# A change to a kernel

A Trainium2 kernel in raw Bass. Each change is traced through the code before it is run; then its result is given, and at the end why.

## The inputs

From the reference program:

~~~python
kernel_name = 'mk_cond_resid_d1_seqx_r2_f48a25'
_drawn_inputs = setup_inputs
def setup_inputs(seed: int=0):
    np.random.seed(seed)
    _w = jnp.asarray
    def _rec_inputs():
        import jax
        import jax.numpy as jnp
        _rk = jax.random.key(seed)
        x = -7.109e-05 + 0.9999 * jax.random.normal(jax.random.fold_in(_rk, 1), (128, 128, 512), jnp.float32)
        _lenS = 128 - jax.random.randint(jax.random.fold_in(_rk, 7), (128,), 0, max(1, 128 // 4) + 1, jnp.int32)
        _lenS2 = 128 - jax.random.randint(jax.random.fold_in(_rk, 8), (128,), 0, max(1, 128 // 4) + 1, jnp.int32)
        itok_B_0_8 = jax.random.randint(jax.random.fold_in(_rk, 11), (128,), 0, 9, jnp.int32)
        return (x, itok_B_0_8)
    x, itok_B_0_8 = _rec_inputs()
    def _L0_cond_setup():
        import jax, jax.numpy as jnp
        import numpy as np
        LN_EPS = 1e-05
        key = jax.random.key(seed)
        ks = jax.random.split(key, 8)
        B, S, H, A, L = (32, 1024, 512, 128, 10)
        return {'hidden_states': jax.random.normal(ks[0], (B, S, H), dtype=jnp.float32), 'language_ids': jax.random.randint(ks[1], (B,), 0, L, dtype=jnp.int64), 'W1': jax.random.normal(ks[2], (L, H, A), dtype=jnp.float32) * (1.0 / np.sqrt(H)), 'b1': jnp.zeros((L, A), dtype=jnp.float32), 'W2': jax.random.normal(ks[3], (L, A, H), dtype=jnp.float32) * (1.0 / np.sqrt(A)), 'b2': jnp.zeros((L, H), dtype=jnp.float32), 'gamma': jnp.ones((L, H), dtype=jnp.float32), 'beta': jnp.zeros((L, H), dtype=jnp.float32)}
    _L0_cond_all = _L0_cond_setup()
    _L0_cond_in = {k: v for k, v in _L0_cond_all.items() if k in ('W1', 'b1', 'W2', 'b2', 'gamma', 'beta')}
    del _L0_cond_all
    return {'x': x, 'itok_B_0_8': itok_B_0_8, 'L0_cond_W1': _L0_cond_in['W1'], 'L0_cond_b1': _L0_cond_in['b1'], 'L0_cond_W2': _L0_cond_in['W2'], 'L0_cond_b2': _L0_cond_in['b2'], 'L0_cond_gamma': _L0_cond_in['gamma'], 'L0_cond_beta': _L0_cond_in['beta']}
def setup_inputs(seed=0):
    import zlib
    import numpy as np
    out = dict(_drawn_inputs(seed))
    spreads = {'L0_cond_b1': (0.0, 0.1),
     'L0_cond_b2': (0.0, 0.1),
     'L0_cond_gamma': (1.0, 0.2),
     'L0_cond_beta': (0.0, 0.1)}
    factors = {}
    for name, (base, spread) in spreads.items():
        noise = np.random.default_rng([zlib.crc32(name.encode()), seed]).standard_normal(out[name].shape)
        drawn = base * np.exp(spread * noise) if base else spread * noise
        out[name] = jnp.asarray(drawn.astype(out[name].dtype))
    for name, factor in factors.items():
        out[name] = (out[name] * factor).astype(out[name].dtype)
    return out
~~~

## The kernel

This version passes the check below.

~~~python
from contextlib import ExitStack
import concourse.bass as bass
from concourse import mybir
F32 = mybir.dt.float32
F32R = mybir.dt.float32r
BF16 = mybir.dt.bfloat16
I32 = mybir.dt.int32
ALU = mybir.AluOpType
ACT = mybir.ActivationFunctionType
LN_EPS = 1e-5
UNROLL = 16
PAIRS = UNROLL // 2
Y_BANKS = 4
LAG = 4
START_LAG = 5
H_SLOTS = 16
H_T_SLOTS = 4
B2_BY_POOL = (1, 5, 9, 13)
B2_LATE = 2
W2_SLOTS = 3
NORM_LAG = 4
def build(nc, x, ids, w1, b1, w2, b2, gamma, beta, out):
    B, S, H = x.shape
    L, _, A = w1.shape
    C = H // 128
    TURNS = B // UNROLL
    W_CHUNKS = 5
    LC = L // W_CHUNKS
    X_AFTER_W2 = (1, 3)
    HIGH_BY_DVE, HIGH_BY_POOL, HIGH_BY_ACT = (0, 2, 3, 4), (1,), ()
    assert S == 128 and A == 128 and H == 512 and B % UNROLL == 0 and TURNS > 2
    x_pairs = x.rearrange("(n b) s h -> s n b h", b=2)
    out_pairs = out.rearrange("(n b) s h -> s n b h", b=2)
    with ExitStack() as ctx:
        def sb(name, shape, dt):
            return ctx.enter_context(nc.sbuf_tensor(name, shape, dt))
        def psum(name, shape, dt):
            return ctx.enter_context(nc.psum_tensor(name, shape, dt))
        def sem(name):
            return ctx.enter_context(nc.semaphore(name))
        w1_all = sb("w1_all", [128, L, C, A], F32)
        w2_stage = sb("w2_stage", [128, W2_SLOTS, LC, H], F32)
        w2_high = sb("w2_high", [128, L, H], F32R)
        w2_low = sb("w2_low", [128, L, H], F32R)
        gamma_all = sb("gamma_all", [128, L, H], F32)
        b2_all = sb("b2_all", [128, L, H], F32)
        x_b2 = sb("x_b2", [128, 2, H], F32)
        beta_all = sb("beta_all", [128, L, H], F32)
        b1_all = sb("b1_all", [128, L], F32)
        rows = sb("rows", [3 * L, H], F32)
        cut = sb("cut", [128, 3, H], BF16)
        parts = sb("parts", [128, H], BF16)
        pick_row = sb("pick_row", [128, 3 * L], BF16)
        pick = sb("pick", [128, 3 * L, 128], BF16)
        identity = sb("identity", [128, 128], F32)
        ids_raw = sb("ids_raw", [1, B], I32)
        ids_fix = sb("ids_fix", [1, 2, B], F32)
        lang_ids = sb("lang_ids", [1, B], I32)
        eps = sb("eps", [128, 1], F32)
        x_io = sb("x_io", [128, UNROLL, H], F32)
        x_T = sb("x_T", [128, 2, C, S], F32)
        h_rows = sb("h_rows", [128, 2, A], F32)
        h_T = sb("h_T", [128, H_T_SLOTS, S], F32)
        h_high = sb("h_high", [128, H_SLOTS, S], F32R)
        h_low = sb("h_low", [128, H_SLOTS, S], F32R)
        squares = cut
        row_sum = sb("row_sum", [128, UNROLL], F32)
        mean = sb("mean", [128, UNROLL], F32)
        sq_sum = sb("sq_sum", [128, UNROLL], F32)
        table_load = sb("table_load", [128, 1], F32)
        std = sb("std", [128, UNROLL], F32)
        rstd = sb("rstd", [128, UNROLL], F32)
        ps_T = [psum(f"ps_T{i}", [128, C, S], F32) for i in range(2)]
        ps_h = psum("ps_h", [128, H], F32)
        ps_hT = psum("ps_hT", [128, H], F32)
        ps_y = [psum(f"ps_y{i}", [128, H], F32) for i in range(Y_BANKS)]
        s_ids = sem("s_ids")
        s_b1 = sem("s_b1")
        s_rows = sem("s_rows")
        s_b2 = sem("s_b2")
        x_b2_ready = sem("x_b2_ready")
        s_w1 = sem("s_w1")
        s_w2 = [sem(f"s_w2_{n}") for n in range(W_CHUNKS)]
        w2_high_ready = [sem(f"w2_high_ready{n}") for n in range(W_CHUNKS)]
        w2_low_ready = sem("w2_low_ready")
        x_loaded = [sem(f"x_loaded{i}") for i in range(PAIRS)]
        ids_step = sem("ids_step")
        ids_ready = sem("ids_ready")
        set_ready = sem("set_ready")
        parts_zero = sem("parts_zero")
        identity_ready = sem("identity_ready")
        pick_step = sem("pick_step")
        pick_ready = sem("pick_ready")
        cut_step = sem("cut_step")
        parts_ready = sem("parts_ready")
        spread = sem("spread")
        spread_act = sem("spread_act")
        spread_dve = sem("spread_dve")
        x_beta_ready = sem("x_beta_ready")
        x_turned = sem("x_turned")
        x_T_ready = sem("x_T_ready")
        h_summed = sem("h_summed")
        h_rows_ready = sem("h_rows_ready")
        h_turned = sem("h_turned")
        h_high_ready = sem("h_high_ready")
        h_T_ready = sem("h_T_ready")
        h_low_ready = sem("h_low_ready")
        adapted = sem("adapted")
        y_ready = sem("y_ready")
        squared = sem("squared")
        scaled = sem("scaled")
        out_ready = sem("out_ready")
        mean_ready = sem("mean_ready")
        std_ready = sem("std_ready")
        rstd_ready = sem("rstd_ready")
        stored = [sem(f"stored{i}") for i in range(PAIRS)]
        block = ctx.enter_context(nc.Block())
        def langs_of(engine, t, n):
            return nc.values_load_multi_w_load_instructions(
                lang_ids[0:1, bass.ds(t, n)], engines=[engine.engine], min_val=0, max_val=L - 1,
                skip_runtime_bounds_check_because="VectorE keeps lang_ids within the tables")[1]
        def seconds_done(j, first, last):
            if j < 0:
                return 0 if first else j - LAG + 1
            if first:
                return max(0, min(j - LAG, (j - START_LAG) * 3 // 2) + 1)
            if last:
                return min(j, j - LAG + 1 + (j + 1) // (UNROLL // (LAG - 1)))
            return j - LAG + 1
        def seconds(j, first, last):
            return range(seconds_done(j - 1, first, last), seconds_done(j, first, last))
        LEFT = B - seconds_done(UNROLL - 1, False, True) - (TURNS - 1) * UNROLL
        LEFT_NORMS = B - seconds_done(UNROLL - 2, False, True) - (TURNS - 1) * UNROLL
        def spread_to(n):
            return (gamma_all if n < L else beta_all)[:, n % L, :]
        def b2_by_pool(j, first):
            return j in B2_BY_POOL[B2_LATE if first else 0:]
        def b2_slot(j):
            return B2_BY_POOL.index(j) % 2
        def b2_count(i, j):
            return i * len(B2_BY_POOL) + B2_BY_POOL.index(j) + 1 - B2_LATE
        def w2_chunk(table, n):
            return table[:, n * LC:(n + 1) * LC, :]
        def of_lang(table, lang):
            return table[:, bass.ds(lang, 1), :].rearrange("p o h -> p (o h)")
        def all_turns(engine, turn):
            turn(0, True, False)
            with engine.Fori(1, TURNS - 1) as i:
                turn(i, False, False)
            turn(TURNS - 1, False, True)
        @block.sync
        def _(sp):
            sp.dma_start(ids_raw[:, :], ids.rearrange("(a b) -> a b", a=1)).then_inc(s_ids, 16)
            for k, table in enumerate((b2, gamma, beta)):
                sp.dma_start(rows[k * L:(k + 1) * L, :], table).then_inc(s_rows, 16)
            def first_x(k):
                sp.dma_start(x_io[:, 2 * k:2 * k + 2, :], x_pairs[:, k, :, :]).then_inc(x_loaded[k], 16)
            def load_w2(n):
                if n >= W2_SLOTS:
                    sp.wait_ge(w2_low_ready, n - W2_SLOTS + 1)
                sp.dma_start(w2_stage[:, n % W2_SLOTS, :, :], w2[n * LC:(n + 1) * LC].rearrange("l a h -> a l h"))\
                    .then_inc(s_w2[n], 16)
            first_x(0)
            for n in range(W_CHUNKS):
                langs = slice(n * LC, (n + 1) * LC)
                sp.dma_start(w1_all[:, langs, :, :], w1[langs].rearrange("l (c p) a -> p l c a", p=128)).then_inc(s_w1, 16)
                if n == 1:
                    sp.wait_ge(parts_zero, 1)
                    for k in range(3):
                        sp.wait_ge(cut_step, 2 * k + 1)
                        sp.dma_start(parts[32 * k:32 * k + 3 * L, :], cut[0:3 * L, k, :]).then_inc(parts_ready, 16)
            first_x(1)
            for n in range(W_CHUNKS):
                load_w2(n)
                if n in X_AFTER_W2:
                    first_x(2 + X_AFTER_W2.index(n))
            for k in range(2 + len(X_AFTER_W2), PAIRS):
                first_x(k)
            sp.dma_start(b2_all[:, :, :], b2.partition_broadcast(128)).then_inc(s_b2, 16)
            def store_pair(i, k):
                sp.wait_ge(out_ready, i * UNROLL + 2 * k + 2)
                sp.dma_start(out_pairs[:, bass.ds(i * PAIRS + k, 1), :, :].rearrange("s o b h -> s (o b) h"),
                             x_io[:, 2 * k:2 * k + 2, :]).then_inc(stored[k], 16)
            def load_pair(i, k):
                sp.wait_ge(stored[k], 16 * i)
                sp.dma_start(x_io[:, 2 * k:2 * k + 2, :],
                             x_pairs[:, bass.ds(i * PAIRS + k, 1), :, :].rearrange("s o b h -> s (o b) h"))\
                    .then_inc(x_loaded[k], 16)
            def turn(i, first, last):
                for k in range(PAIRS):
                    if last and k == PAIRS - 1:
                        for b in range(2):
                            sp.wait_ge(out_ready, B - 1 + b)
                            sp.dma_start(out[B - 2 + b], x_io[:, UNROLL - 2 + b, :]).then_inc(stored[k], 16)
                        continue
                    store_pair(i, k)
                    if k == 0 and not first:
                        load_pair(i, PAIRS - 1)
                    elif k > 0 and not last:
                        load_pair(i + 1, k - 1)
            all_turns(sp, turn)
            for k in range(PAIRS):
                sp.wait_ge(stored[k], 16 * (TURNS + (k == PAIRS - 1)))
        @block.gpsimd
        def _(pool):
            nc.gpsimd.memset(parts[:, :], 0.0).then_inc(parts_zero, 1)
            nc.gpsimd.memset(identity[:, :], 0.0).then_inc(set_ready, 1)
            nc.gpsimd.memset(pick_row[:, :], 0.0).then_inc(set_ready, 1)
            nc.gpsimd.memset(eps[:, :], LN_EPS).then_inc(set_ready, 1)
            pool.wait_ge(set_ready, 3)
            for g in range(3):
                nc.gpsimd.affine_select(out=pick_row[:, :], in_=pick_row[:, :], compare_op=ALU.not_equal, fill=1.0,
                                        base=-32 * g, pattern=[[-1, 3 * L]], channel_multiplier=1).then_inc(pick_step, 1)
                pool.wait_ge(pick_step, g + 1)
            nc.gpsimd.affine_select(out=identity[:, :], in_=identity[:, :], compare_op=ALU.not_equal, fill=1.0,
                                    base=0, pattern=[[-1, 128]], channel_multiplier=1).then_inc(identity_ready, 1)
            def low_h(t, j):
                pool.wait_ge(h_high_ready, t + 1)
                pool.wait_ge(h_T_ready, t + 1)
                nc.gpsimd.tensor_tensor(h_low[:, j % H_SLOTS, :], h_T[:, j % H_T_SLOTS, :],
                                        h_high[:, j % H_SLOTS, :].bitcast(F32), ALU.subtract).then_inc(h_low_ready, 1)
            pool.wait_ge(ids_ready, 1)
            for n in HIGH_BY_POOL:
                pool.wait_ge(s_w2[n], 16)
                nc.gpsimd.tensor_copy(w2_chunk(w2_high, n), w2_stage[:, n % W2_SLOTS, :, :]).then_inc(w2_high_ready[n], 1)
            pool.wait_ge(spread_act, L)
            pool.wait_ge(spread_dve, L)
            def add_beta(t, j, lang):
                pool.wait_ge(y_ready, t + 1)
                nc.gpsimd.tensor_tensor(x_io[:, j, :], x_io[:, j, :], of_lang(beta_all, lang), ALU.add)\
                    .then_inc(x_beta_ready, 1)
            def add_b2(t, j, lang, fresh):
                if not fresh:
                    pool.wait_ge(y_ready, t - 7)
                nc.gpsimd.tensor_tensor(x_b2[:, b2_slot(j), :], x_io[:, j, :], of_lang(b2_all, lang), ALU.add)\
                    .then_inc(x_b2_ready, 1)
            def turn(i, first, last):
                behind = 0 if first else LAG + 1
                langs = langs_of(pool, i * UNROLL - behind, UNROLL - 1 + behind)
                for j in range(UNROLL):
                    t = i * UNROLL + j
                    if not (first and j == 0):
                        low_h(t - 1, (j - 1) % UNROLL)
                    if b2_by_pool(j - 1, first):
                        if first:
                            pool.wait_ge(s_b2, 16)
                        add_b2(t - 1, j - 1, langs[j - 1 + behind], first)
                    for u in seconds(j - 1, first, last):
                        add_beta(i * UNROLL + u, u % UNROLL, langs[u + behind])
            all_turns(pool, turn)
            low_h(B - 1, UNROLL - 1)
            langs = langs_of(pool, B - LEFT_NORMS, LEFT_NORMS)
            for k in range(LEFT_NORMS, 0, -1):
                add_beta(B - k, UNROLL - k, langs[LEFT_NORMS - k])
        @block.scalar
        def _(act):
            act.dma_start(b1_all[:, :], b1.rearrange("l a -> a l"), allow_slow_non_contiguous=True).then_inc(s_b1, 16)
            act.wait_ge(set_ready, 3)
            nc.scalar.activation(table_load[:, :], eps[:, :], ACT.Sqrt, bias=eps[:, 0:1])
            act.wait_ge(pick_step, 3)
            for k in (1, 2, 0):
                nc.scalar.copy(pick[:, k * L:(k + 1) * L, :],
                               pick_row[:, k * L:(k + 1) * L].unsqueeze(2).broadcast_to([128, L, 128])).then_inc(pick_ready, 1)
            act.wait_ge(ids_ready, 1)
            first_langs = langs_of(act, 0, UNROLL - 1)
            for n in range(0, 2 * L, 2):
                act.wait_ge(spread, n + 1)
                nc.scalar.copy(spread_to(n), ps_y[n % Y_BANKS][:, :]).then_inc(spread_act, 1)
            def copy_x_T(t, j, fresh):
                act.wait_ge(x_turned, t + 1)
                if not fresh:
                    act.wait_ge(h_summed, t - 1)
                nc.scalar.copy(x_T[:, j % 2, :, :], ps_T[j % 2][:, :, :]).then_inc(x_T_ready, 1)
            def copy_h(t, j):
                act.wait_ge(h_summed, t + 1)
                nc.scalar.copy(h_rows[:, j % 2, :], ps_h[:, 0:A]).then_inc(h_rows_ready, 1)
            def relu(t, j, lang, fresh):
                act.wait_ge(h_turned, t + 1)
                if not fresh:
                    act.wait_ge(adapted, t - H_SLOTS + 1)
                if not (fresh and j < H_T_SLOTS):
                    act.wait_ge(h_low_ready, t - H_T_SLOTS + 1)
                bias = b1_all[:, bass.ds(lang, 1)]
                nc.scalar.activation(h_high[:, j % H_SLOTS, :], ps_hT[:, 0:S], ACT.Relu, bias=bias).then_inc(h_high_ready, 1)
                nc.scalar.activation(h_T[:, j % H_T_SLOTS, :], ps_hT[:, 0:S], ACT.Relu, bias=bias).then_inc(h_T_ready, 1)
            def square(t, j):
                act.wait_ge(y_ready, t + 1)
                nc.scalar.activation(squares[:, j % 2, :], ps_y[j % Y_BANKS][:, :], ACT.Square, scale=-float(H),
                                     bias=row_sum[:, j:j + 1], accum_out=sq_sum[:, j:j + 1]).then_inc(squared, 1)
            def root(t, j):
                act.wait_ge(squared, t + 1)
                nc.scalar.activation(std[:, j - 1:j + 1], sq_sum[:, j - 1:j + 1], ACT.Sqrt, scale=float(H) ** -3,
                                     bias=eps[:, 0:1]).then_inc(std_ready, 1)
            def turn(i, first, last):
                behind = 0 if first else 1
                langs = first_langs if first else langs_of(act, i * UNROLL - behind, UNROLL - 1 + behind)
                for j in range(UNROLL):
                    t = i * UNROLL + j
                    if not (first and j == 0):
                        relu(t - 1, (j - 1) % UNROLL, langs[j - 1 + behind], first)
                    if not (last and j == UNROLL - 1):
                        copy_x_T(t + 1, (j + 1) % UNROLL, first and j < 1)
                    copy_h(t, j)
                    if first and j + 1 in HIGH_BY_ACT:
                        high_w2(j + 1)
                    for u in seconds(j - 1, first, last):
                        norm_sums(i * UNROLL + u, u % UNROLL)
            def high_w2(n):
                act.wait_ge(s_w2[n], 16)
                nc.scalar.copy(w2_chunk(w2_high, n), w2_stage[:, n % W2_SLOTS, :, :]).then_inc(w2_high_ready[n], 1)
            def norm_sums(t, j):
                square(t, j)
                if j % 2 == 1:
                    root(t, j)
            act.wait_ge(s_b1, 16)
            copy_x_T(0, 0, True)
            all_turns(act, turn)
            relu(B - 1, UNROLL - 1, langs_of(act, B - 1, 1)[0], False)
            for k in range(LEFT_NORMS, 0, -1):
                norm_sums(B - k, UNROLL - k)
        @block.tensor
        def _(pe):
            def turn_x(t, i, j):
                if j % 2 == 0:
                    pe.wait_ge(x_loaded[j // 2], 16 * (i + 1))
                for c in range(C):
                    last = nc.tensor.transpose(ps_T[j % 2][:, c, :], x_io[:, j, c * 128:(c + 1) * 128], identity[:, :])
                last.then_inc(x_turned, 1)
            def first_product(t, j, lang):
                pe.wait_ge(x_T_ready, t + 1)
                for c in range(C):
                    last = nc.tensor.matmul(ps_h[:, 0:A], x_T[:, j % 2, c, :],
                                            w1_all[:, bass.ds(lang, 1), c, :].rearrange("p o a -> p (o a)"),
                                            start=(c == 0), stop=(c == C - 1))
                last.then_inc(h_summed, 1)
            def turn_h(t, j):
                pe.wait_ge(h_rows_ready, t + 1)
                nc.tensor.transpose(ps_hT[:, 0:S], h_rows[:, j % 2, :], identity[:, :]).then_inc(h_turned, 1)
            def second_product(t, j, lang, fresh, early):
                h = j % H_SLOTS
                if not fresh:
                    pe.wait_ge(out_ready, t - Y_BANKS + 1)
                bank = ps_y[j % Y_BANKS][:, :]
                with_b2 = not b2_by_pool(j, early)
                if with_b2:
                    nc.tensor.matmul(bank, of_lang(pick, lang), parts[:, :], start=True, stop=False)
                pe.wait_ge(h_high_ready, t + 1)
                nc.tensor.matmul(bank, h_high[:, h, :], of_lang(w2_high, lang), start=not with_b2, stop=False)
                nc.tensor.matmul(bank, h_high[:, h, :], of_lang(w2_low, lang), start=False, stop=False)
                pe.wait_ge(h_low_ready, t + 1)
                nc.tensor.matmul(bank, h_low[:, h, :], of_lang(w2_high, lang), start=False, stop=True)\
                    .then_inc(adapted, 1)
            def turn(i, first, last):
                behind = 0 if first else LAG
                langs = first_langs if first else langs_of(pe, i * UNROLL - behind, UNROLL + behind)
                for j in range(UNROLL):
                    t = i * UNROLL + j
                    early = first and j <= START_LAG
                    if not early:
                        turn_h(t - 1, (j - 1) % UNROLL)
                    if not (last and j == UNROLL - 1):
                        turn_x(t + 1, i + (j + 1) // UNROLL, (j + 1) % UNROLL)
                    if early and j > 0:
                        turn_h(t - 1, (j - 1) % UNROLL)
                    first_product(t, j, langs[j + behind])
                    if first and j == START_LAG:
                        for n in range(W_CHUNKS):
                            pe.wait_ge(w2_high_ready[n], 1)
                        pe.wait_ge(w2_low_ready, W_CHUNKS)
                    for u in seconds(j, first, last):
                        second_product(i * UNROLL + u, u % UNROLL, langs[u + behind], first and u < Y_BANKS, first)
            pe.wait_ge(identity_ready, 1)
            turn_x(0, 0, 0)
            pe.wait_ge(ids_ready, 1)
            first_langs = langs_of(pe, 0, UNROLL)
            pe.wait_ge(parts_ready, 48)
            pe.wait_ge(pick_ready, 1)
            for n in range(2 * L):
                if n == L:
                    pe.wait_ge(pick_ready, 2)
                if n >= Y_BANKS:
                    pe.wait_ge(spread_dve if n % 2 else spread_act, (n - Y_BANKS) // 2 + 1)
                nc.tensor.matmul(ps_y[n % Y_BANKS][:, :], pick[:, L + n, :], parts[:, :], start=True, stop=True)\
                    .then_inc(spread, 1)
            pe.wait_ge(s_w1, 16 * W_CHUNKS)
            pe.wait_ge(spread_act, L)
            pe.wait_ge(spread_dve, L)
            pe.wait_ge(pick_ready, 3)
            all_turns(pe, turn)
            turn_h(B - 1, UNROLL - 1)
            langs = langs_of(pe, B - LEFT, LEFT)
            for k in range(LEFT, 0, -1):
                second_product(B - k, UNROLL - k, langs[LEFT - k], False, False)
        @block.vector
        def _(dve):
            dve.wait_ge(s_ids, 16)
            nc.vector.tensor_scalar(ids_fix[:, 0, :], ids_raw[:, :], 0.0, float(L), ALU.is_lt, ALU.mult).then_inc(ids_step, 1)
            dve.wait_ge(ids_step, 1)
            nc.vector.tensor_tensor(ids_fix[:, 1, :], ids_raw[:, :], ids_fix[:, 0, :], ALU.add).then_inc(ids_step, 1)
            dve.wait_ge(ids_step, 2)
            nc.vector.tensor_scalar(lang_ids[:, :], ids_fix[:, 1, :], 0.0, float(L - 1), ALU.max, ALU.min).then_inc(ids_ready, 1)
            dve.wait_ge(s_rows, 3 * 16)
            nc.vector.tensor_copy(cut[0:3 * L, 0, :], rows[:, :]).then_inc(cut_step, 1)
            dve.wait_ge(cut_step, 1)
            nc.vector.tensor_tensor(rows[:, :], rows[:, :], cut[0:3 * L, 0, :], ALU.subtract).then_inc(cut_step, 1)
            dve.wait_ge(cut_step, 2)
            nc.vector.tensor_copy(cut[0:3 * L, 1, :], rows[:, :]).then_inc(cut_step, 1)
            dve.wait_ge(cut_step, 3)
            nc.vector.tensor_tensor(rows[:, :], rows[:, :], cut[0:3 * L, 1, :], ALU.subtract).then_inc(cut_step, 1)
            dve.wait_ge(cut_step, 4)
            nc.vector.tensor_copy(cut[0:3 * L, 2, :], rows[:, :]).then_inc(cut_step, 1)
            for n in range(1, 2 * L, 2):
                dve.wait_ge(spread, n + 1)
                nc.vector.tensor_copy(spread_to(n), ps_y[n % Y_BANKS][:, :]).then_inc(spread_dve, 1)
            dve.wait_ge(spread_act, L)
            dve.wait_ge(spread_dve, L)
            for n in range(W_CHUNKS):
                if n in HIGH_BY_DVE:
                    dve.wait_ge(s_w2[n], 16)
                    nc.vector.tensor_copy(w2_chunk(w2_high, n), w2_stage[:, n % W2_SLOTS, :, :]).then_inc(w2_high_ready[n], 1)
                dve.wait_ge(w2_high_ready[n], 1)
                nc.vector.tensor_tensor(w2_chunk(w2_low, n), w2_stage[:, n % W2_SLOTS, :, :], w2_chunk(w2_high, n).bitcast(F32),
                                        ALU.subtract).then_inc(w2_low_ready, 1)
            dve.wait_ge(ids_ready, 1)
            def add_x(t, i, j, early):
                dve.wait_ge(adapted, t + 1)
                x_rows = x_io[:, j, :]
                if b2_by_pool(j, early):
                    dve.wait_ge(x_b2_ready, b2_count(i, j))
                    x_rows = x_b2[:, b2_slot(j), :]
                bank = ps_y[j % Y_BANKS][:, :]
                nc.vector.scalar_tensor_tensor(bank, bank, 1.0, x_rows, ALU.mult, ALU.add,
                                               accum_out=row_sum[:, j:j + 1]).then_inc(y_ready, 1)
            def means(t, j):
                dve.wait_ge(y_ready, t + 1)
                nc.vector.tensor_scalar(mean[:, j - 1:j + 1], row_sum[:, j - 1:j + 1], 1.0 / H, None, ALU.mult)\
                    .then_inc(mean_ready, 1)
            def invert(q, j):
                dve.wait_ge(std_ready, q + 1)
                nc.vector.reciprocal(rstd[:, j:j + 2], std[:, j:j + 2]).then_inc(rstd_ready, 1)
            def scale(t, q, j, lang):
                if j % 2 == 0:
                    dve.wait_ge(mean_ready, q + 1)
                    dve.wait_ge(squared, t + 2)
                bank = ps_y[j % Y_BANKS][:, :]
                nc.vector.scalar_tensor_tensor(bank, bank, mean[:, j:j + 1], of_lang(gamma_all, lang),
                                               ALU.subtract, ALU.mult).then_inc(scaled, 1)
            def finish(t, q, j):
                if j % 2 == 0:
                    dve.wait_ge(rstd_ready, q + 1)
                dve.wait_ge(scaled, t + 1)
                dve.wait_ge(x_beta_ready, t + 1)
                nc.vector.scalar_tensor_tensor(x_io[:, j, :], ps_y[j % Y_BANKS][:, :], rstd[:, j:j + 1],
                                               x_io[:, j, :], ALU.mult, ALU.add).then_inc(out_ready, 1)
            def step(i, j, langs, has_norm, has_means, has_sum, early=False):
                t = i * UNROLL + j
                late = (j - NORM_LAG) % UNROLL
                q = (i + (j - NORM_LAG) // UNROLL) * PAIRS + late // 2
                if has_norm:
                    if late % 2 == 0:
                        invert(q, late)
                        for b in range(2):
                            scale(t - NORM_LAG, q, late + b, langs[b])
                    finish(t - NORM_LAG, q, late)
                if has_means and j % 2 == 1:
                    means(t - 2, (j - 2) % UNROLL)
                if has_sum:
                    add_x(t - 1, i + (j - 1) // UNROLL, (j - 1) % UNROLL, early)
            def turn(i, first, last):
                behind = 0 if first else NORM_LAG
                langs = langs_of(dve, i * UNROLL - behind, UNROLL - NORM_LAG + behind)
                for j in range(UNROLL):
                    has_norm = not (first and j < NORM_LAG)
                    step(i, j, langs[j - NORM_LAG + behind:] if has_norm else None, has_norm,
                         not (first and j < 2), not (first and j == 0), first)
            all_turns(dve, turn)
            langs = langs_of(dve, B - NORM_LAG, NORM_LAG)
            for j in range(NORM_LAG):
                step(TURNS, j, langs[j:], True, j == 1, j == 0)
INPUTS = ["x", "itok_B_0_8", "L0_cond_W1", "L0_cond_b1", "L0_cond_W2", "L0_cond_b2", "L0_cond_gamma", "L0_cond_beta"]
def kernel(**inputs):
    import numpy as np
    import concourse.bacc as bacc
    from concourse.bass_utils import run_bass_kernel_spmd
    nc = bacc.Bacc("TRN2", target_bir_lowering=False, num_devices=1)
    arrays, args = {}, []
    for name in INPUTS:
        a = np.ascontiguousarray(inputs[name])
        arrays[f"in_{name}"] = a
        args.append(nc.dram_tensor(f"in_{name}", a.shape, mybir.dt.from_np(a.dtype), kind="ExternalInput").ap())
    out = nc.dram_tensor("out", inputs["x"].shape, F32, kind="ExternalOutput").ap()
    build(nc, *args, out)
    return run_bass_kernel_spmd(nc, [arrays], core_ids=[0]).results[0]["out"]
~~~

## The check

Each version is built for the chip and then run in the instruction-level simulator with its race detector on. The run must end, and the outputs must be finite and agree with the reference within bounds. A version can fail by a data race, a semaphore race, a deadlock, NaN or inf, wrong values, a read of memory that it has not written, or a refusal by the build. The simulator fills memory that was never written with NaN and refuses most reads of bytes that still belong to an earlier tile. The race detector takes semaphore waits and drains, with what follows from them, as order. Queue order serves between TensorE's matmuls and transposes, except in the row-tile case below; on another engine it does not order a compute instruction's write after an earlier compute instruction's read, whatever the distance. It also counts as data races, when nothing orders them, two engines on one PSUM bank and 32-partition quadrant, reads included; two matmuls from different row tiles of one tiling mode into one bank and quadrant; and two Pool instructions in which different Q7 cores both read or both write the same 16 partitions, the cores being counted from each operand's start partition. A wait on an engine's compute instruction covers its earlier compute instructions. Most reads of SBUF or PSUM bytes last written under another tensor's name are refused, padding included.

## Change 1, to the kernel above

~~~diff
--- before.py
+++ after.py
@@ -12,7 +12,7 @@
 PAIRS = UNROLL // 2
 Y_BANKS = 4
 LAG = 4
-START_LAG = 5
+START_LAG = 6
 H_SLOTS = 16
 H_T_SLOTS = 4
 B2_BY_POOL = (1, 5, 9, 13)
@@ -438,30 +438,37 @@
             def invert(q, j):
                 dve.wait_ge(std_ready, q + 1)
                 nc.vector.reciprocal(rstd[:, j:j + 2], std[:, j:j + 2]).then_inc(rstd_ready, 1)
-            def scale(t, q, j, lang):
+            def scaled_rows(j, at_end):
+                return x_b2[:, j % 2, :] if at_end else ps_y[j % Y_BANKS][:, :]
+            def scale(t, q, j, lang, at_end):
                 if j % 2 == 0:
                     dve.wait_ge(mean_ready, q + 1)
-                    dve.wait_ge(squared, t + 2)
+                    if not at_end:
+                        dve.wait_ge(squared, t + 2)
                 bank = ps_y[j % Y_BANKS][:, :]
-                nc.vector.scalar_tensor_tensor(bank, bank, mean[:, j:j + 1], of_lang(gamma_all, lang),
+                nc.vector.scalar_tensor_tensor(scaled_rows(j, at_end), bank, mean[:, j:j + 1], of_lang(gamma_all, lang),
                                                ALU.subtract, ALU.mult).then_inc(scaled, 1)
-            def finish(t, q, j):
+            def finish(t, q, j, at_end):
                 if j % 2 == 0:
                     dve.wait_ge(rstd_ready, q + 1)
                 dve.wait_ge(scaled, t + 1)
                 dve.wait_ge(x_beta_ready, t + 1)
-                nc.vector.scalar_tensor_tensor(x_io[:, j, :], ps_y[j % Y_BANKS][:, :], rstd[:, j:j + 1],
+                nc.vector.scalar_tensor_tensor(x_io[:, j, :], scaled_rows(j, at_end), rstd[:, j:j + 1],
                                                x_io[:, j, :], ALU.mult, ALU.add).then_inc(out_ready, 1)
             def step(i, j, langs, has_norm, has_means, has_sum, early=False):
                 t = i * UNROLL + j
                 late = (j - NORM_LAG) % UNROLL
                 q = (i + (j - NORM_LAG) // UNROLL) * PAIRS + late // 2
+                at_end = not has_means and late >= UNROLL - 2
                 if has_norm:
                     if late % 2 == 0:
-                        invert(q, late)
+                        if not at_end:
+                            invert(q, late)
                         for b in range(2):
-                            scale(t - NORM_LAG, q, late + b, langs[b])
-                    finish(t - NORM_LAG, q, late)
+                            scale(t - NORM_LAG, q, late + b, langs[b], at_end)
+                        if at_end:
+                            invert(q, late)
+                    finish(t - NORM_LAG, q, late, at_end)
                 if has_means and j % 2 == 1:
                     means(t - 2, (j - 2) % UNROLL)
                 if has_sum:
~~~

### Trace

**Step 1. The hunks.**
- Hunk 1: `START_LAG` goes from 5 to 6. It enters `seconds_done(first)`, PE's `early`, and the `w2_high_ready`/`w2_low_ready` waits.
- Hunk 2a: new `scaled_rows`. With `at_end`, `scale` reads `ps_y[j % 4]`, writes `x_b2[:, j % 2, :]` and drops `dve.wait_ge(squared, t + 2)`.
- Hunk 2b: with `at_end`, `finish` reads `x_b2` instead of the bank.
- Hunk 2c: `step` computes `at_end` and, when it is set, moves `invert` (waits `std_ready`) after the two `scale` calls.

**Step 2. `START_LAG = 6`: counts.** For the first turn, `seconds_done = max(0, min(j-4, (j-6)*3//2) + 1)`.

| j | 5 | 6 | 7 | 8 | 9 | 10 | 11 | 15 |
|---|---|---|---|---|---|---|---|---|
| min | -2 | 0 | 1 | 3 | 4 | 6 | 7 | 11 |
| done | 0 | 1 | 2 | 4 | 5 | 7 | 8 | 12 |

The next turn starts from `seconds_done(-1) = -4`, sample 12 for i = 1; the formula gives `-1 - 4 + 1 = -4`, so it joins the 12 done at j = 15. No sample is skipped or repeated. The first `second_product` is at j = 6, after the W2 waits at `j == START_LAG`.

**Step 3. `START_LAG = 6`: is there a cycle?** `second_product` u=4 at PE j=9 waits `out_ready >= 1`. `finish(0)` runs in DVE step 4 and needs these:
- `scale` waits `squared >= 2`. ACT does `seconds(j-1)`, so square 0 is at j=7 and square 1 at j=8. Both follow `copy_h(8)`, which needs PE `first_product(8)`, issued before PE j=9.
- DVE steps 1 to 3 need `adapted` up to 3, which PE j=8 gives (u=2,3).
- `x_beta_ready >= 1` comes from Pool j=7, after `low_h(6)`, which needs `relu(6)` and `turn_h(6)` at PE j=7.

At PE j=10, u=5 and u=6 need `out_ready` 2 and 3. `finish(2)` in DVE step 6 needs `squared >= 4`. Squares 2 and 3 are at ACT j=9, after `copy_h(9)`, and need `y_ready` 4, from step 4. DVE step 5 ends with `add_x(4)`, needing `adapted` 5 from PE j=9. `add_beta(2)` is at Pool j=9. That iteration's `low_h(8)` needs `turn_h(8)` at PE j=9. Pool j=10 `add_b2(9)` serves `add_x(9)` much later. Every wait points to an earlier PE iteration, so no cycle shows.

The `early` order at j=6 puts `turn_x(7)` before `turn_h(5)`. `turn_h(5)` overwrites `ps_hT`, read by `relu(4)`. It waits `h_rows_ready >= 6`, from `copy_h(5)`, which follows `relu(4)` on ACT. `turn_x(7)` overwrites `ps_T[1]`, read by `copy_x_T(5)`; PE j=5 waited `x_T_ready >= 6`. Both are covered.

**Step 4. Where `at_end` holds.** The expression is `not has_means and late >= 14`.
- First turn, j=0 and 1: `has_means` is False and late = 12, 13, so False. At j=2,3 `has_means` is True and `has_norm` False.
- Other turns: `has_means` is always True.
- Tail `step(TURNS, j, ..., True, j == 1, j == 0)`: j=0,1 give late 12, 13, so False. j=2,3 give late 14, 15 with `has_means` False, so True.

Only samples 126 and 127 are affected, in banks `ps_y[2]` and `ps_y[3]`.

**Step 5. Tail step j=2: what has DVE waited on?** Here t = 130, `t - NORM_LAG` = 126, and q = (8 - 1)·8 + 7 = 63. The removed wait was `squared >= 128`. `invert(63, 14)`, with `std_ready >= 64`, now follows both `scale` calls. The ACT-side waits DVE has passed earlier are:
- Tail j=0: `invert(62, 12)` waits `std_ready >= 63`, and `scale(124, ...)` waits `squared >= 126`. These cover ACT up to `root(125)`, which follows `square(125)`.
- Tail j=0 `add_x(127)` waits `adapted >= 128`. That reaches ACT through `h_low_ready` 128 and `relu(127)`. `LEFT_NORMS`: `seconds_done(14, last) = min(14, 11 + 15 // 5) = 14`, so 128 − 14 − 112 = 2. ACT's tail is `relu(127)`, then `norm_sums(126)`, then `norm_sums(127)`. The squares come after `relu(127)` and are not covered.
- `finish(124)` and `finish(125)` wait `x_beta_ready` 125 and 126, on Pool. `add_beta` waits only `y_ready`, which says nothing of `squared`.
- `mean_ready >= 64` is DVE's own.

So no wait on DVE's path covers `square(126)` or `square(127)` before the two `scale` calls.

**Step 6. The accesses.** ACT `square(126)` waits `y_ready >= 127` and reads `ps_y[14 % 4]` = `ps_y[2]`, all 128 partitions. `square(127)` waits `y_ready >= 128` and reads `ps_y[3]`. DVE `scale` reads `bank = ps_y[j % Y_BANKS]` for j = 14 and 15, the same banks.

Does ACT wait for the scales instead? `square` waits only `y_ready`, which `add_x(126)` and `add_x(127)` raise before the scales. `root` waits `squared`. Nothing on ACT waits `scaled`.

Both accesses are now reads, because the output moved to `x_b2`. The Trainium skill, "PSUM — Partial Sum Buffer", states that two engines on one bank and quadrant at once collide even when ScalarE and VectorE both only read. The check counts the same case as a data race, reads included. The pairs `square(126)`/`scale` j=14 and `square(127)`/`scale` j=15 have no order in either direction.

**Step 7. The write to `x_b2`.** `x_b2` is `[128, 2, 512]` F32 in SBUF, a legal VectorE output, with one PSUM tensor input. Pool's last writes are `add_b2` for j=9 (slot 0) and j=13 (slot 1) of turn 7. DVE waited `x_b2_ready` for both in `add_x(121)` and `add_x(125)`. Those DVE reads come before the new write on the same engine, and queue order does not cover that. `add_x(127)` raises `y_ready` 128, `means(127)` waits for it, and `scale` j=14 waits `mean_ready >= 64`. A wait on an engine's compute instruction covers its earlier compute instructions, so the write follows both reads.

**Step 8. `finish` at the end.** `finish(126)` waits `rstd_ready >= 64`, given by the moved `invert`, then `scaled >= 127` and `x_beta_ready >= 127`. `finish(127)` waits `scaled >= 128` and reads slot 15 % 2 = 1, the slot `scale` wrote. Both SBUF inputs start at partition 0. The arithmetic is unchanged, so the values would agree with the reference.

**Step 9. Forecast.** The `START_LAG` change shows no cycle in the trips run, and the `x_b2` reuse is ordered. The missing order in steps 5 and 6 lies in the wait structure and holds on every schedule: ScalarE and VectorE read `ps_y[2]`, then `ps_y[3]`, with nothing between them. The detector is expected to report a PSUM bank conflict between `square(126)` and the first `at_end` `scale`.

Verdict before the run: it fails with a data race (chance of passing: 4 in 100).

### Result

The version failed with a data race.

~~~text
PsumBankConflict: PSUM bank conflict (core 0): DVE READ(ps_y2) and the earlier Activation READ(ps_y2) both use PSUM bank 6, partitions 0-31, and nothing orders them: the earlier instruction is Activation instruction #717 and engine DVE is only synchronized with Activation instructions through #716.
Prior Instruction I-2069 : ACT Activation wait:S[y_ready]>=127 out=[dt.bfloat16@cut_set:[[1536, 128], [1, 512]], dt.float32@sq_sum_set+14:[[16, 128], [1, 1]]] in=[dt.float32@ps_y2_set:[[512, 128], [1, 512]], dt.float32@row_sum_set+14:[[16, 128], [1, 1]], -512, 0] func=ActivationFunctionType.Square  update:S[squared]++1
Current Instruction I-5764 : DVE TensorScalarPtr out=[dt.float32@x_b2_set:[[1024, 128], [1, 512]]] in=[dt.float32@ps_y2_set:[[512, 128], [1, 512]], dt.float32@mean_set+14:[[16, 128], [1, 1]], dt.float32@gamma_all_set:R[DVE_tmp_5769][[5120, 128], [1, 512]]] op0=AluOpType.subtract reverse0=False op1=AluOpType.mult reverse1=False apply_transpose=False is_tensor_scalar_addr=False is_scalar_tensor_tensor=True is_tensor_tensor_scan=False negate_second_output=False  update:S[scaled]++1
~~~

## Trying a fix

Steps 5 and 6 found this fault: ACT #717 is `square(126)`, which waits `y_ready` 127, and DVE knows ACT only through #716. Each `at_end` `scale` needs its own bank's square counted first. `step` passes t = 126 to both calls, so the waits must reach 127, then 128.

~~~diff
--- before.py
+++ after.py
@@ -446,4 +446,6 @@
                     if not at_end:
                         dve.wait_ge(squared, t + 2)
+                if at_end:
+                    dve.wait_ge(squared, t + 1 + j % 2)
                 bank = ps_y[j % Y_BANKS][:, :]
                 nc.vector.scalar_tensor_tensor(scaled_rows(j, at_end), bank, mean[:, j:j + 1], of_lang(gamma_all, lang),
~~~

`squared` 127 orders `square(126)` before the read of `ps_y[2]`, and 128 orders `square(127)` before `ps_y[3]`. ACT raises both after waiting only for `y_ready`, so no cycle arises. The `root` that `invert` awaits stays behind both squares. An increment to 128 beside the wait for 127 comes after the counted ones on ACT. The remaining risk is a fault in the later `x_b2` accesses, which steps 7 and 8 found ordered. Chance of passing: 94 in 100.

The patched version passed the check.

The pass confirms `START_LAG = 6`, the `x_b2` reuse and the moved `invert` together in the simulator; the patched version was not run on a chip. The waits cure the fault. They give up the overlap of each `at_end` `scale` with its own square, but `scale` of sample 126 may still run beside `square(127)`. No run tested the `START_LAG` hunk or the second wait, for 128, alone.

## Why change 1 failed

Two engines on one PSUM bank and 32-partition quadrant need an order between them even when both only read. The check counts it as a race, and the Trainium skill, "PSUM — Partial Sum Buffer", states it for ScalarE and VectorE. Before the change two waits protected these reads: `squared` at `t + 2`, and the `std_ready` wait in `invert`, which stood ahead of both scales and follows both squares through `root`. By that page a chip is harmed too if the reads overlap in time: a `PSUM_COLLISION` error and wrong data for the readers.

The trace in hindsight. Steps 5 and 6 decided it: they listed the tail waits that could link DVE to ACT and found that none reaches the squares.

Step 3 is wrong in "Both follow `copy_h(8)`". Square 0 is issued at ACT j=7, after `copy_h(7)`; only square 1, at j=8, follows `copy_h(8)`. The finding of no cycle is unaffected.

The patched version keeps `START_LAG = 6` and the `x_b2` accesses, so its pass bears out steps 2, 7 and 8, and the finding of step 3, in the simulator. No message reported the `ps_y[3]` pair; it rests on the code.

To carry over. When a change drops a wait because an in-place PSUM write was redirected to SBUF, check whether another engine can still read or write that bank and quadrant with no order to the remaining access, a read included. Also check whether a moved instruction carried a wait that ordered the same pair.
